# A change to a kernel

A Trainium2 kernel in Tile. Each change is traced through the code before it is run; then its result is given, and at the end why.

## The inputs

From the reference program:

~~~python
kernel_name = 'mk_flamingo_gated_d4_seqx_r8_0dbdb7'
~~~

The reference program's inputs, by name, type and shape:

~~~text
x: float32 [2, 256, 256]
ctx_2048: float32 [2, 512, 256]
mask_BxS2_bk0: bool [2, 512]
g_xattn: float32 [4]
g_ffn: float32 [4]
L0_ffn_W_up: float32 [1024, 256]
L0_ffn_W_gate: float32 [1024, 256]
L0_ffn_W_down: float32 [256, 1024]
L1_xattn_Wq: float32 [256, 2048]
L1_xattn_Wk: float32 [256, 2048]
L1_xattn_Wv: float32 [256, 2048]
L1_xattn_Wo: float32 [2048, 256]
L1_ffn_w_gate_up: float32 [2048, 256]
L1_ffn_w_down: float32 [256, 1024]
L2_xattn_Wq: float32 [256, 256]
L2_xattn_Wg: float32 [256, 256]
L2_xattn_bg: float32 [256]
L2_xattn_Wkv: float32 [512, 256]
L2_xattn_Wo: float32 [256, 256]
L2_ffn_router_w: float32 [256, 8]
L2_ffn_gate_w: float32 [8, 256, 512]
L2_ffn_up_w: float32 [8, 256, 512]
L2_ffn_down_w: float32 [8, 512, 256]
L3_ffn_router: float32 [256, 8]
L3_ffn_w_up_gate: float32 [8, 256, 352]
L3_ffn_w_down: float32 [8, 176, 256]
L3_ffn_shared_w_up_gate: float32 [256, 1408]
L3_ffn_shared_w_down: float32 [704, 256]
~~~

## The kernel

This version passes the check below. Parts that the changes do not touch are left out, as marked.

~~~python
from collections import deque
from contextlib import ExitStack
from functools import partial
import concourse.bass as bass
import concourse.tile as tile
from concourse import mybir
from concourse.masks import make_identity
from concourse._compat import with_exitstack
F32 = mybir.dt.float32
F32R = mybir.dt.float32r
I32 = mybir.dt.int32
U8 = mybir.dt.uint8
AF = mybir.ActivationFunctionType
ALU = mybir.AluOpType
AX = mybir.AxisListType
P = 128
NT = 4
D = 256
T = NT * P
B = 2
M = 512
E = 8
WCOLS = 2048
WBUFS = 8
SLOTS = 12
BLK = 32
Q4, Q2 = 11, 15
QUADS = 6
CAP = 160
J = 704
JCH = [(i * P, min(P, J - i * P)) for i in range(6)]
FCH = [(i * P, P) for i in range(8)]
ICH2 = [(i * P, P) for i in range(4)]
ICH3 = [(0, 88), (88, 88)]
@with_exitstack
def flamingo(ctx: ExitStack, tc: tile.TileContext, a: dict, out: bass.AP):
    nc = tc.nc
    def pool(name, bufs, space=None):
        kw = {} if space is None else {"space": space}
        return ctx.enter_context(tc.tile_pool(name=name, bufs=bufs, **kw))
    const = pool("const", 1)
    q4 = pool("q4", Q4)
# ... lines 43 to 49 stand in the diff
    ctxT = const.tile([P, 2, B * M], F32, name="ctxT")
    graw = const.tile([P, 8], F32, name="graw")
    def load_context(queue, tile, b):
        if tile is ctx_nat:
            queue.dma_start(ctx_nat[:, b], a["ctx"][b * M : (b + 1) * M, :].rearrange("(h p r) d -> p h (r d)", p=P, r=2))
        else:
            queue.dma_start(ctxT[:, :, b * M : (b + 1) * M],
                            a["ctxT"][:, b * M : (b + 1) * M].rearrange("(k p) m -> p k m", p=P))
    def load_x(queue, b):
        queue.dma_start(x[:, 2 * b : 2 * b + 2, :], a["x"][b * 256 : (b + 1) * 256, :].rearrange("(n p) d -> p n d", p=P))
    load_x(nc.sync, 0)
    load_context(nc.scalar, ctx_nat, 0)
    load_context(nc.sync, ctxT, 0)
    load_x(nc.scalar, 1)
    load_context(nc.sync, ctx_nat, 1)
    nc.scalar.dma_start(graw[:, 0:4], a["g_xattn"].partition_broadcast(P))
    nc.scalar.dma_start(graw[:, 4:8], a["g_ffn"].partition_broadcast(P))
    load_context(nc.sync, ctxT, 1)
    slab = const.tile([P, SLOTS, WCOLS], F32, name="slab")
    def load(i, name):
        rows, cols = a[name].shape
        nc.sync.dma_start(slab[0:rows, i, 0:cols], a[name])
        return slab[0:rows, i, 0:cols]
    def load_group(g):
        w = slab[:, 2 * g : 2 * g + 2, :].rearrange("p s c -> p (s c)")
        nc.sync.dma_start(w, a["l1_all"][g])
        return ([w[:, i * 1024 : (i + 1) * 1024].rearrange("p (k c) -> p k c", k=2) for i in range(3)]
                + [w[:, 3072:4096].rearrange("p (h d) -> p h d", d=D)])
    l0_w = [load(10, "l0_up"), load(11, "l0_gate"), load(4, "l0_down")]
    l1_w = [load_group(0), load_group(1)]
    mask_words = const.tile([P, B * M // 4], I32, name="mask_words")
    nc.sync.dma_start(mask_words, a["mask"].partition_broadcast(P))
    mask_u8 = mask_words.bitcast(U8)
    bg = const.tile([P, 2], F32, name="bg")
    nc.sync.dma_start(bg, a["bg"])
    router2 = const.tile([P, 2, E], F32, name="router2")
    nc.sync.dma_start(router2, a["router2"].rearrange("(k p) e -> p k e", p=P))
    router3 = const.tile([P, 2, E], F32, name="router3")
    nc.sync.dma_start(router3, a["router3"].rearrange("(k p) e -> p k e", p=P))
    woT2 = const.tile([P, 2, D], F32, name="woT2")
    nc.sync.dma_start(woT2, a["woT2"].rearrange("(k p) e -> p k e", p=P))
    ident = const.tile([P, P], F32, name="ident")
    make_identity(nc, ident)
    ones = const.tile([P, P], F32, name="ones")
    nc.gpsimd.memset(ones, 1.0)
    before = const.tile([P, P], F32, name="before")
    nc.gpsimd.affine_select(out=before, in_=ones, compare_op=ALU.is_gt, fill=0.0, base=0,
                            pattern=[[1, P]], channel_multiplier=-1)
    same_head = const.tile([P, 8, 16], F32, name="same_head")
    blk = [[-16, 8], [0, 16]]
    nc.gpsimd.affine_select(out=same_head, in_=ones.rearrange("p (h c) -> p h c", c=16), compare_op=ALU.is_ge,
                            fill=0.0, base=0, pattern=blk, channel_multiplier=1)
    nc.gpsimd.affine_select(out=same_head, in_=same_head, compare_op=ALU.is_ge, fill=0.0, base=15,
                            pattern=[[16, 8], [0, 16]], channel_multiplier=-1)
    same_flat = same_head.rearrange("p h c -> p (h c)")
    par = const.tile([P, 2], F32, name="par")
    for i in range(2):
        nc.vector.reduce_sum(par[:, i : i + 1], same_head[:, i::2, 0], axis=AX.X)
    eps_ln = const.tile([P, 1], F32, name="eps_ln")
    nc.gpsimd.memset(eps_ln, 1e-5)
    less_half = const.tile([P, 1], F32, name="less_half")
    nc.gpsimd.memset(less_half, -0.5)
    eps_z = const.tile([P, 1], F32, name="eps_z")
    nc.gpsimd.memset(eps_z, 1e-6)
    rev = const.tile([P, NT, E], F32, name="rev")
    for e in range(E):
        nc.gpsimd.memset(rev[:, :, e : e + 1], float(E - e))
    base3 = const.tile([P, NT, E], F32, name="base3")
    for e in range(E):
        last_const = nc.gpsimd.memset(base3[:, :, e : e + 1], float(CAP * e))
    dram = pool("slots", 1, bass.MemoryType.DRAM)
    xg = dram.tile([E * CAP, D], F32, name="xg")
# ... lines 122 to 127 left out
    turn = [0]
    def evict(dst, src):
        turn[0] ^= 1
        if turn[0]:
# ... lines 132 to 135 left out
    def later(fn, lag=2):
        pending.append(fn)
        while len(pending) > lag:
            pending.popleft()()
    def flush():
        while pending:
            pending.popleft()()
    def norm_tile(n, xn, root=False):
        st = small.tile([P, 6], F32, tag="st", name="st", bufs=4)
        mv = small.tile([P, 2], F32, tag="mv", name="mv", bufs=4)
        rstd = small.tile([P, 1], F32, tag="rstd", name="rstd", bufs=4)
        nc.vector.bn_stats(st, x[:, n, :])
        nc.vector.bn_aggr(mv, st)
        if root:
            nc.scalar.activation(rstd, mv[:, 1:2], AF.Sqrt, bias=eps_ln)
            nc.vector.reciprocal(rstd, rstd)
        else:
            nc.gpsimd.tensor_tensor(rstd, mv[:, 1:2], eps_ln, ALU.add)
            nc.gpsimd.tensor_tensor(rstd, rstd, less_half, ALU.pow)
        nc.vector.tensor_scalar(xn[:, n, :], x[:, n, :], mv[:, 0:1], rstd, ALU.subtract, ALU.mult)
    def norm_tiles(take):
        xn = q4.tile([P, NT, D], F32, tag="q4", name="xn")
        for n in range(NT):
            norm_tile(n, xn)
            tr = ps_tr.tile([P, 2, P], F32, tag="tr", name="tr")
            for k in range(2):
                nc.tensor.transpose(tr[:, k, :], xn[:, n, k * P : (k + 1) * P], ident)
            take(n, tr)
        return xn
    def normed_T(keep=False):
        xT = q4.tile([P, 2, T], F32, tag="q4", name="xT")
        xn = norm_tiles(lambda n, tr: nc.scalar.copy(xT[:, :, n * P : (n + 1) * P], tr))
        return (xn, xT) if keep else xT
    def by_batch(chunks, split=2):
        for b in range(B):
            for ci in range(split):
                yield ci, chunks[ci], slice(b * 256, (b + 1) * 256)
        for ci in range(split, len(chunks)):
            yield ci, chunks[ci], slice(0, T)
    def mm(shape=None):
        return ps_mm.tile(shape or [P, 512], F32, tag="mm", name="mm")
    def chain(dst, pairs):
        for i, (lhsT, rhs) in enumerate(pairs):
            nc.tensor.matmul(dst, lhsT=lhsT, rhs=rhs, start=(i == 0), stop=(i == len(pairs) - 1))
    def add_to_x(n, acc, scalar, cols=slice(0, D)):
        return nc.vector.scalar_tensor_tensor(x[:, n, cols], acc, scalar, x[:, n, cols], ALU.mult, ALU.add)
    def behind(i, j, reason):
        tc.add_manual_dep(i.ins, j.ins.name, mybir.DependencyInfo(
            mybir.DependencyClass.NoSync, mybir.DependencyReason.DATA), reason=reason)
    def softmax_rows(scores, total):
        nmax = small.tile([P, 1], F32, tag="nmax", name="nmax")
        nc.vector.reduce_max(nmax, scores, axis=AX.X, negate=True)
        pr = q2.tile([P, M], F32, tag="q2", name="prob")
        nc.scalar.activation(pr, scores, AF.Exp, bias=nmax, accum_out=total)
        return pr
    def hidden(xT, chunks, act_w, lin_w, hT):
        ps = {}
        for ci, (off, sz), ts in by_batch(chunks):
            if ci not in ps:
                ps[ci] = mm(), mm()
            pa, pb = ps[ci]
            for w, p in ((act_w, pa), (lin_w, pb)):
                chain(p[:sz, ts], [(w(k, off, sz), xT[:, k, ts]) for k in range(2)])
            if ts.stop == T:
                s = q2.tile([P, T], F32, tag="q2", name="silu")
                nc.scalar.activation(s[:sz, :], pa[:sz, :], AF.Silu)
                nc.vector.tensor_mul(hT[ci // 2][:sz, ci % 2, :], s[:sz, :], pb[:sz, :])
    def down(hT, chunks, w, scalar):
        for n in range(NT):
            acc = ps_acc.tile([P, D], F32, tag="acc", name="acc")
            chain(acc, [(hT[ci // 2][:sz, ci % 2, n * P : (n + 1) * P], w(ci, sz)) for ci, (_, sz) in enumerate(chunks)])
            add_to_x(n, acc, scalar(n))
    def ternary_sum(w, last):
        part = small.tile([P, 1], F32, tag="tq", name="tq_part")
        i = nc.vector.tensor_reduce(part, w, AX.X, ALU.add, apply_absolute_value=True)
# ... lines 211 to 223 stand in the diff
            wi = w[:, i * 1024 : (i + 1) * 1024]
            t = q4.tile([P, 1024], F32, tag="q4", name="tern")
            nc.gpsimd.tensor_scalar(t, wi, sc[:, 2:3], None, ALU.is_lt)
            signs.append(q4.tile([P, 1024], F32R, tag="q4", name="signs"))
            nc.vector.scalar_tensor_tensor(signs[-1], wi, sc[:, 1:2], t, ALU.is_gt, ALU.subtract)
        return sc[:, 0:1]
    signs = []
    def halves(hi, lo, v):
        top = q2.tile([P, T], F32, tag="q2", name="top")
        nc.vector.tensor_scalar(top.bitcast(I32), v.bitcast(I32), -4096, None, ALU.bitwise_and)
        nc.scalar.copy(hi, top)
        nc.gpsimd.tensor_sub(lo, v, top)
    all_r = const.tile([P, D], F32, name="all_r")
    all_t = const.tile([P, D], F32, name="all_t")
    nc.gpsimd.memset(all_r, 0.0)
    nc.gpsimd.memset(all_t, 0.0)
    xn = q4.tile([P, NT, D], F32, tag="q4", name="xn")
    qm = slab[:, 5, :].rearrange("p (n i d) -> p n i d", n=NT, i=2)
    for n in range(NT):
        norm_tile(n, xn, root=True)
        for i in range(2):
            nc.vector.tensor_scalar(qm[:, n, i, :], xn[:, n, :], par[:, i : i + 1], 0.25, ALU.mult, ALU.mult)
    nc.scalar.activation(tg, graw, AF.Tanh)
    vo = slab[:, 6:8, :].rearrange("p s (x h i c) -> p s x h i c", x=4, i=2, c=32)
    ctxT_rows = ctxT.rearrange("p k (b i r) -> p k b i r", b=B, r=2)
    for i in range(2):
        nc.vector.memset(vo[:, :, :, :, i, 16 - 16 * i : 32 - 16 * i], 1.0)
    for b in range(B):
        for c in range(4):
            rows = ctxT_rows[:, c % 2, b, :, c // 2].rearrange("p (h i c) -> p h i c", i=2, c=16)
            for i in range(2):
                j = nc.gpsimd.tensor_copy(vo[:, b, c, :, i, 16 * i : 16 * i + 16], rows[:, :, i, :])
                behind(j, last_const, "the constants do not wait for a load")
    swap = const.tile([P, P], F32, name="swap")
    id4, sw4 = (t.rearrange("p (j w c) -> p j w c", j=4, w=2) for t in (ident, swap))
    for w in range(2):
# ... lines 260 to 279 stand in the diff
    def l0_values(b, hf, i, half, es, acc, mixed):
        for k in range(2):
# ... lines 282 to 288 stand in the diff
        if half:
            for m, t in enumerate(mixed):
                ours = par[:, (i + m) % 2 : (i + m) % 2 + 1]
                if i == 0:
                    nc.vector.tensor_scalar_mul(t, acc, ours)
                else:
                    nc.vector.scalar_tensor_tensor(t, acc, ours, t, ALU.mult, ALU.add)
# ... lines 296 to 313 stand in the diff
            for half in range(2):
                b, hf = n // 2, n % 2
                es = l0_scores(b, hf, i, half)
                yield partial(l0_values, b, hf, i, half, es, acc, mixed)
    finish = None
    for n in range(NT):
        both = q2.tile([P, 2, D], F32, tag="q2", name="mixed")
        mixed = [both[:, m, :] for m in range(2)]
        part = ternary_sum(l0_w[n], ends) if n < 3 else None
        for step, values in enumerate(quarter(n, mixed, part)):
            flush()
            later(values)
            if step == 1 and finish:
                finish()
        finish = lambda n=n, mixed=mixed, part=part: l0_finish(n // 2, n % 2, mixed, part)
    flush()
# ... lines 330 to 335 stand in the diff
        for mt in range(8):
            p = mm()
            chain(p, [(ctxT[:, k, mt * P : (mt + 1) * P], l1_w[g][2][:, k, :])
                      for k in range(2)])
            nc.scalar.copy(v[:, mt, :], p)
        return v
    def l1_keys_of(h):
        kT = q4.tile([P, B * M], F32, tag="q4", name="kT")
        for b in range(B):
            p = mm()
            chain(p, [(l1_w[h // 4][1][:, k, (h % 4) * HD : (h % 4 + 1) * HD], ctxT[:, k, b * M : (b + 1) * M])
                      for k in range(2)])
            nc.scalar.copy(kT[:, b * M : (b + 1) * M], p)
        return kT
    v_next = l1_values_of(0)
    def transposed(pr, dst, view=None):
        tr = ps_tr.tile([P, 4, P], F32, tag="tr", name="tr")
        for c in range(4):
            nc.tensor.transpose(tr[:, c, :], pr[:, c * P : (c + 1) * P] if view is None else view(pr, c), ident)
        evict(dst, tr)
    def dense_ffn(layer, act, lin, dn):
        xT = normed_T()
        aw = act.rearrange("p (k e) -> p k e", k=2)
        lw = lin.rearrange("p (k e) -> p k e", k=2)
        dw = dn.rearrange("p (c d) -> p c d", d=D)
        hT = [q4.tile([P, 2, T], F32, tag="q4", name="hT") for _ in range(4)]
        hidden(xT, FCH, lambda k, o, s: aw[:, k, o : o + s], lambda k, o, s: lw[:, k, o : o + s], hT)
        down(hT, FCH, lambda c, s: dw[:, c, :], lambda n: gf(layer))
    def ternary_ffn():
        xs = [q4.tile([P, 2, T], F32R, tag="q4", name="xs") for _ in range(2)]
        def split(n, tr):
            cols = slice(n * P, (n + 1) * P)
            top = q1.tile([P, 2, P], F32, tag="q1", name="topx")
            nc.vector.tensor_scalar(top.bitcast(I32), tr.bitcast(I32), -4096, None, ALU.bitwise_and)
            nc.scalar.copy(xs[0][:, :, cols], top)
            nc.vector.tensor_sub(xs[1][:, :, cols], tr, top)
        norm_tiles(split)
        s2 = small.tile([P, 1], F32, tag="s2", name="s2", bufs=1)
        nc.vector.tensor_mul(s2, scales[1], scales[2])
        nc.vector.tensor_mul(s2, s2, gf(0))
        outs = [ps_acc.tile([P, T], F32, tag="acc", name="outT") for _ in range(2)]
        def l0_down(c, h):
            w = signs[4 + c // 4].rearrange("p (c d) -> p c d", d=D)[:, c % 4, :]
            for dh in range(2):
                for i in range(2):
                    nc.tensor.matmul(outs[dh], lhsT=w[:, dh * P : (dh + 1) * P], rhs=h[:, i, :],
                                     start=(c == 0 and i == 0), stop=(c == 7 and i == 1))
        ps = {}
        for c, _, ts in by_batch(FCH):
            if c not in ps:
                ps[c] = mm(), mm()
            for w, p in zip((0, 2), ps[c]):
                chain(p[:, ts], [(signs[w + k][:, c * P : (c + 1) * P], h[:, k, ts]) for k in range(2) for h in xs])
            if ts.stop == T:
                s = q2.tile([P, T], F32, tag="q2", name="silu")
                nc.scalar.activation(s, ps[c][0], AF.Silu, scale=scales[0])
                nc.vector.tensor_mul(s, s, ps[c][1])
                h = q4.tile([P, 2, T], F32R, tag="q4", name="hT")
                halves(h[:, 0, :], h[:, 1, :], s)
                later(lambda c=c, h=h: l0_down(c, h), 1)
        flush()
        for dh in range(2):
            p = outs[dh]
            o = q2.tile([P, T], F32, tag="q2", name="o0")
            nc.scalar.copy(o, p)
            tr = ps_tr.tile([P, NT, P], F32, tag="tr", name="tr")
            for n in range(NT):
                nc.tensor.transpose(tr[:, n, :], o[:, n * P : (n + 1) * P], ident)
            cols = x[:, :, dh * P : (dh + 1) * P]
            nc.vector.scalar_tensor_tensor(cols, tr, s2, cols, ALU.mult, ALU.add)
    ternary_ffn()
    l1_w += [load_group(2), load_group(3)]
    keys = deque(l1_keys_of(h) for h in range(2))
    xT = normed_T()
    def l1_scores(b, qT, kT):
        cols = slice(b * 256, (b + 1) * 256)
        es = []
        for half in range(2):
# ... lines 414 to 417 left out
            e = q2.tile([P, 2, D], F32, tag="q2", name="e1")
            nc.scalar.activation(e, s, AF.Exp)
            es.append(e)
        t = q2.tile([P, 2, D], F32, tag="q2", name="t1")
        nc.vector.tensor_add(t, es[0], es[1])
        nc.vector.tensor_add(t[:, 0, :], t[:, 0, :], t[:, 1, :])
        return es, t
    def l1_attend(b, hl, v, es, t, oT):
        acc = ps_acc.tile([P, 2, D], F32, tag="acc", name="acc")
        chain(acc[:, 0, :], [(v[:, b * 4 + c, hl * HD : (hl + 1) * HD], es[c // 2][:, c % 2, :]) for c in range(4)])
        chain(acc[:, 1, :], [(ones, t[:, 0, :])])
        r = q1.tile([P, D], F32, tag="q1", name="r1")
        nc.vector.reciprocal(r, acc[:, 1, :])
# ... lines 431 to 433 left out
    def l1_out(g, oTs):
        wo = l1_w[g][3]
        for n in range(NT):
            acc = ps_acc.tile([P, D], F32, tag="acc", name="acc")
# ... lines 438 to 444 left out
    for g in range(4):
        v, oTs = v_next, []
        for hl in range(4):
            h = 4 * g + hl
            kT = keys.popleft()
            qT = q2.tile([P, T], F32, tag="q2", name="qT")
# ... lines 451 to 453 left out
            oT = q2.tile([P, T], F32, tag="q2", name="oT")
            oTs.append(oT)
            for b in range(B):
                es, t = l1_scores(b, qT, kT)
                later(lambda b=b, hl=hl, v=v, es=es, t=t, oT=oT: l1_attend(b, hl, v, es, t, oT), 1)
            if h < 14:
                keys.append(l1_keys_of(h + 2))
# ... lines 461 to 472 left out
    own = small.tile([P, QUADS], F32, tag="own", name="own", bufs=1)
    own_i = small.tile([P, QUADS], I32, tag="own_i", name="own_i", bufs=1)
    nc.gpsimd.iota(own_i, pattern=[[P, QUADS]], base=0, channel_multiplier=1)
    nc.vector.tensor_copy(own, own_i)
    upto = small.tile([P, E, E], F32, tag="upto", name="upto", bufs=1)
    nc.vector.tensor_tensor(upto, iota[:, 0:E].unsqueeze(1).to_broadcast([P, E, E]),
                            iota[:, 0:E].unsqueeze(2).to_broadcast([P, E, E]), ALU.is_le)
    near = small.tile([P, E], F32, tag="near", name="near", bufs=1)
    far = small.tile([P, E], F32, tag="far", name="far", bufs=1)
    nc.vector.tensor_copy(near, iota[:, 0:512:64])
    nc.vector.tensor_scalar(far, near, -1.0, 448.0, ALU.mult, ALU.add)
# ... lines 484 to 497 left out
    def feature_map(dst, z):
        t = q2.tile(list(z.shape), F32, tag="q2", name="fm")
        nc.vector.tensor_scalar_min(t, z, 0.0)
        nc.scalar.activation(t, t, AF.Exp)
        nc.vector.scalar_tensor_tensor(dst, z, 0.0, t, ALU.max, ALU.add)
    k2 = [q4.tile([P, 4, D], F32, tag="q4", name="k2") for _ in range(B)]
    v2 = [q4.tile([P, 3, 2, P + 1], F32, tag="q4", name="v2") for _ in range(3)]
# ... lines 505 to 511 left out
    kv = q2.tile([P, B, 2, P], F32, tag="q2", name="kv")
    ks = q2.tile([P, B, 2, P], F32, tag="q2", name="ks")
    for b in range(B):
        for dh in range(2):
            p = ps_acc.tile([P, D], F32, tag="acc", name="acc")
# ... lines 517 to 531 left out
    for b in range(B):
# ... lines 533 to 537 left out
        for dh in range(2):
# ... lines 539 to 544 left out
            nc.vector.reciprocal(z, z)
            nc.vector.tensor_mul(gate2[:, dh, cols], gate2[:, dh, cols], z)
        for n in range(2 * b, 2 * b + 2):
            acc = ps_acc.tile([P, D], F32, tag="acc", name="acc")
# ... lines 549 to 551 left out
    def router_logits(xT, router):
        p = ps_acc.tile([P, NT, E], F32, tag="acc", name="acc")
# ... lines 554 to 556 left out
    def ranks(hot, counts=None):
        if counts is not None:
            c = mm([P, NT, E])
            chain(c, [(ones, hot)])
            nc.vector.reduce_sum(counts, c.rearrange("p n e -> p e n"), axis=AX.X)
        p = ps_acc.tile([P, NT, E], F32, tag="acc", name="acc")
        nc.tensor.matmul(p, lhsT=before, rhs=hot, start=True, stop=False)
        for i in range(1, NT):
            nc.tensor.matmul(p[:, i:, :], lhsT=ones, rhs=hot[:, 0 : NT - i, :], start=False, stop=(i == NT - 1))
        return p
    def rtile(shape=(P, NT, E)):
        return small.tile(list(shape), F32, tag=f"r{len(shape)}", name="route", bufs=12)
# ... lines 569 to 582 left out
    nc.scalar.activation(prob, p, AF.Exp, scale=-1.0)
    nc.vector.tensor_scalar_add(prob, prob, 1.0)
    nc.vector.reciprocal(prob, prob)
    top, hot = first_max(prob)
    def etile(n=E):
        return small.tile([P, E] if n == E else [P, n], F32, tag=f"e{n}", name="experts", bufs=4 if n == E else 1)
# ... lines 589 to 596 left out
    nc.vector.tensor_tensor(cum, upto, nb.unsqueeze(1).to_broadcast([P, E, E]), ALU.mult)
# ... lines 598 to 600 left out
    nc.vector.scalar_tensor_tensor(nb, nb, float(BLK), far, ALU.mult, ALU.add)
    t, u = rtile(), rtile()
    nc.vector.tensor_scalar(t, place[:, 0:NT, :], 64.0, None, ALU.is_ge)
    nc.vector.tensor_tensor(t, t, nb.unsqueeze(1).to_broadcast([P, NT, E]), ALU.mult)
    nc.vector.tensor_tensor(u, place[:, 0:NT, :], near.unsqueeze(1).to_broadcast([P, NT, E]), ALU.add)
# ... lines 606 to 610 left out
    for n in range(NT):
        g = q4.tile([P, SL], F32, tag="q4", name="there")
        nc.vector.tensor_scalar(g, iota, slot[:, n : n + 1], None, ALU.is_equal)
        there.append(g)
# ... lines 615 to 619 left out
    owner_i = small.tile([P, E], I32, tag="owner_i", name="owner_i", bufs=1)
    nc.vector.tensor_scalar(owner_i, owner, float(E - 1), None, ALU.min)
    _, owners = nc.values_load_multi_w_load_instructions(
        owner_i[0:1, :], engines=[mybir.EngineType.SP], min_val=0, max_val=E - 1,
        skip_runtime_bounds_check_because="a count, cut at 7")
    diag = q2.tile([P, NT, P], F32, tag="q2", name="diag")
    nc.vector.tensor_tensor(diag, ident.unsqueeze(1).to_broadcast([P, NT, P]),
                            slot.unsqueeze(2).to_broadcast([P, NT, P]), ALU.mult)
    c2 = const.tile([P, NT], F32, name="c2")
    nc.vector.tensor_scalar_mul(c2, top, gf(2))
    xsT = [q4.tile([P, SL], F32, tag="q4", name="xsT") for _ in range(2)]
# ... lines 631 to 636 left out
    row = q2.tile([P, T], F32, tag="q2", name="row")
    p = mm()
    chain(p, [(ones, diag.rearrange("p n t -> p (n t)"))])
# ... lines 640 to 642 left out
    def l2_up(q):
        pa, pb = mm(), mm()
        for w, ps in ((0, pa), (1, pb)):
            for k in range(2):
                for j in range(4):
                    nc.tensor.matmul(ps[j * BLK : (j + 1) * BLK, :], lhsT=xsT[k][:, (4 * q + j) * BLK : (4 * q + j + 1) * BLK],
                                     rhs=gu2[:, home(q, j), w, k, :],
                                     start=(k == 0), stop=(k == 1))
        if q < 4:
            for i in (2 * q, 2 * q + 1):
                nc.sync.dma_start(slab[:, 4 + i, :], a["l2_gu_all"][bass.ds(owners[i], 1), :, :].rearrange("e p c -> (e p) c"))
        s = q2.tile([P, T], F32, tag="q2", name="silu")
        nc.scalar.activation(s, pa, AF.Silu)
        h = q2.tile([P, T], F32, tag="q2", name="h2")
        nc.vector.tensor_mul(h, s, pb)
        return h
    def l2_turn(h):
        hT = q2.tile([P, 4, P], F32, tag="q2", name="hT2")
        transposed(h, hT)
        return hT
    def l2_down(q, hT):
        acc = ps_tr.tile([P, D], F32, tag="tr", name="acc2")
# ... lines 665 to 669 left out
        if q < 4:
            for i in (2 * q, 2 * q + 1):
                nc.sync.dma_start(dn2[:, i, :, :].rearrange("p c d -> p (c d)"),
                                  a["l2_dn_all"][bass.ds(owners[i], 1), :, :].rearrange("e p c -> (e p) c"))
# ... lines 674 to 676 left out
    def l2_back(q, o, y):
        back = q2.tile([P, T], F32, tag="q2", name="back")
        nc.vector.tensor_scalar(back, row, own[:, q : q + 1], None, ALU.is_equal)
        for n in range(NT):
            i = nc.tensor.matmul(y[n // 2][:, n % 2, :], lhsT=back[:, n * P : (n + 1) * P], rhs=o,
                                 start=(q == 0 and n % 2 == 0), stop=(q == QUADS - 1 and n % 2 == 1))
            if n % 2:
                behind(i, first, "the bank's marks are cleared first")
            first = i
    y = [ps_acc.tile([P, 2, D], F32, tag="acc", name="y2") for _ in range(2)]
# ... lines 687 to 708 left out
    nc.vector.tensor_scalar(fill.rearrange("p b m -> p (b m)"), mask_u8, -1.0, 1e30, ALU.add, ALU.mult)
    gvalid = const.tile([P, B], F32, name="gvalid")
    nc.vector.reduce_max(gvalid, mask16, axis=AX.X)
    nc.vector.tensor_scalar(gvalid, gvalid, 16.0, gx(3), ALU.mult, ALU.mult)
    xT = normed_T()
    def l3_scores(n):
# ... lines 715 to 717 left out
        s = q2.tile([P, M], F32, tag="q2", name="s3")
        nc.vector.tensor_mul(s, p, mask16[:, b, :])
        nc.vector.tensor_add(s, s, fill[:, b, :])
        total = small.tile([P, 1], F32, tag="tot", name="tot")
        pr = softmax_rows(s, total)
        r = small.tile([P, 1], F32, tag="rtot", name="rtot")
        nc.vector.reciprocal(r, total)
        nc.vector.tensor_mul(r, r, gvalid[:, b : b + 1])
        return pr, r
    def l3_values(n, pr, r):
        b = n // 2
        pT = q2.tile([P, 4, P], F32, tag="q2", name="pT")
        transposed(pr, pT, lambda t, c: t.rearrange("p (h i r) -> p h i r", h=2, r=2)[:, c // 2, :, c % 2])
        acc = ps_acc.tile([P, D], F32, tag="acc", name="acc")
        chain(acc, [(pT[:, c, :], ctx_nat[:, b, c // 2, (c % 2) * D : (c % 2 + 1) * D]) for c in range(4)])
# ... lines 733 to 743 left out
    nc.vector.tensor_scalar(rest, hot1, -1.0, 1.0, ALU.mult, ALU.add)
    nc.vector.tensor_mul(rest, rest, lg)
    nc.vector.scalar_tensor_tensor(rest, hot1, -3.0e38, rest, ALU.mult, ALU.add)
# ... lines 747 to 751 left out
    nc.vector.scalar_tensor_tensor(near, place, float(CAP - 1), base3, ALU.min, ALU.add)
# ... lines 753 to 756 left out
    for k, hot in enumerate((hot1, hot2)):
# ... lines 758 to 764 left out
        nc.vector.scalar_tensor_tensor(g, kept[:, k, :], -4096.0, s, ALU.mult, ALU.add)
        nc.vector.tensor_scalar_add(goes[:, k, :], g, 4096.0)
    sent = []
    for n in range(NT):
        for k in range(2):
            i = nc.gpsimd.indirect_dma_start(
                out=xg, out_offset=bass.IndirectOffsetOnAxis(ap=goes[:, k, n : n + 1], axis=0),
                in_=xn[:, n, :], in_offset=None, bounds_check=E * CAP - 1, oob_is_err=False)
            for other in sent:
                tc.declare_no_dep(i.ins, other.ins, reason="disjoint rows")
            sent.append(i)
    hS = [q4.tile([P, 2, T], F32, tag="q4", name="hS") for _ in range(3)]
# ... lines 777 to 779 left out
    nc.scalar.activation(w2_, w2_, AF.Exp)
    nc.vector.tensor_scalar_add(w1, w2_, 1.0)
    nc.vector.reciprocal(w1, w1)
# ... lines 783 to 788 left out
    for g in range(5):
        t = q2.tile([P, 2, D], F32, tag="q2", name="xg_sb")
        back = nc.sync.dma_start(t, xg_rows[g])
        for i in sent:
            tc.add_manual_dep(back.ins, i.ins.name, mybir.DependencyInfo(mybir.DependencyClass.Sync, mybir.DependencyReason.DATA),
                              reason="rows of every scatter are read")
        tr = ps_tr.tile([P, 4, P], F32, tag="tr", name="tr")
        for k in range(2):
            for r in range(2):
                nc.tensor.transpose(tr[:, 2 * k + r, :], t[:, r, k * P : (k + 1) * P], ident)
        evict(xgT[:, :, g * 2 * P : (g + 1) * 2 * P], tr.rearrange("p (k r) s -> p k (r s)", k=2))
    def l3_hidden(e):
# ... lines 801 to 806 left out
        s = q2.tile([88, 2, CAP], F32, tag="q2", name="silu3")
        nc.scalar.activation(s, pa, AF.Silu)
        hT = q2.tile([88, 2, CAP], F32, tag="q2", name="hT3")
        nc.vector.tensor_mul(hT, s, pb)
        return hT
    def l3_down(e, hT):
        dw = dn3[e // 4].rearrange("p (e c d) -> p e c d", e=4, d=D)[:, e % 4]
        acc = ps_acc.tile([80, 2, D], F32, tag="acc", name="acc")
        for h in range(2):
            chain(acc[:, h, :], [(hT[:, c, h * 80 : h * 80 + 80], dw[:, c, :]) for c in range(2)])
        o = q2.tile([80, 2, D], F32, tag="q2", name="o3")
# ... lines 818 to 824 left out
    for n in range(NT):
        o = q2.tile([P, 2, D], F32, tag="q2", name="o3g")
        for k in range(2):
            nc.gpsimd.indirect_dma_start(
                out=o[:, k, :], out_offset=None, in_=og,
                in_offset=bass.IndirectOffsetOnAxis(ap=slots[:, k, n : n + 1], axis=0))
# ... lines 831 to 833 left out
    off = small.tile([P, 2], F32, tag="off", name="off", bufs=1)
    nc.vector.tensor_reduce(off[:, 0:1], all_t, AX.X, ALU.max)
    nc.vector.reciprocal(off[:, 0:1], off[:, 0:1])
# ... lines 837 to 841 left out
    good = ps_acc.tile([P, D], F32, tag="acc", name="good")
    nc.tensor.matmul(good[:, 0:1], lhsT=ones, rhs=off[:, 0:1], start=True, stop=True)
    bad = small.tile([P, 1], I32, tag="bad", name="bad", bufs=1)
    nc.vector.tensor_scalar(bad, good[:, 0:1], float(P), None, ALU.is_lt)
    return nc.values_load(bad[0:1, 0:1], min_val=0, max_val=1, skip_runtime_bounds_check_because="a comparison's result is 0 or 1")
@with_exitstack
def general(ctx: ExitStack, tc: tile.TileContext, a: dict, out: bass.AP):
    nc = tc.nc
    def pool(name, bufs, space=None):
        kw = {} if space is None else {"space": space}
        return ctx.enter_context(tc.tile_pool(name=name, bufs=bufs, **kw))
# ... lines 853 to 858 left out
    ps_mm = pool("ps_mm", 4, bass.MemoryType.PSUM)
    ps_tr = pool("ps_tr", 2, bass.MemoryType.PSUM)
    ps_acc = pool("ps_acc", 2, bass.MemoryType.PSUM)
    x = const.tile([P, NT, D], F32, name="x")
    nc.sync.dma_start(x, a["x"].rearrange("(n p) d -> p n d", p=P))
    ctx_nat = const.tile([P, B, 2, 2 * D], F32, name="ctx_nat")
    nc.sync.dma_start(
        ctx_nat.rearrange("p b h c -> p (b h) c"),
# ... lines 867 to 891 left out
    def load_more():
        while len(tiles) < len(order):
# ... lines 894 to 902 left out
            rows, cols = a[nm].shape
# ... lines 904 to 907 left out
            else:
                assert cols <= WCOLS
                w = wpool.tile([rows, cols], F32, tag="w", name=nm)
# ... lines 911 to 918 left out
    ones = const.tile([P, P], F32, name="ones")
    nc.gpsimd.memset(ones, 1.0)
    before = const.tile([P, P], F32, name="before")
    nc.gpsimd.affine_select(out=before, in_=ones, compare_op=ALU.is_gt, fill=0.0, base=0,
# ... lines 923 to 925 left out
    nc.gpsimd.affine_select(out=same_head, in_=ones.rearrange("p (h c) -> p h c", c=16), compare_op=ALU.is_ge,
# ... lines 927 to 945 left out
    turn = [0]
    def evict(dst, src):
        turn[0] ^= 1
        if turn[0]:
# ... lines 950 to 953 left out
    def later(fn, lag=2):
        pending.append(fn)
# ... lines 956 to 960 left out
    def layernorm():
        st = small.tile([P, NT, 6], F32, tag="st", name="st", bufs=2)
        mv = small.tile([P, NT, 2], F32, tag="mv", name="mv", bufs=2)
        rstd = small.tile([P, NT], F32, tag="rstd", name="rstd", bufs=2)
        xn = xnp.tile([P, NT, D], F32, tag="xn", name="xn", bufs=1)
# ... lines 966 to 969 left out
        nc.vector.reciprocal(rstd, rstd)
        for n in range(NT):
            nc.vector.tensor_scalar(xn[:, n, :], x[:, n, :], mv[:, n, 0:1], rstd[:, n : n + 1],
                                    ALU.subtract, ALU.mult)
        return xn
    def normed_T():
        xn = layernorm()
        xT = xnp.tile([P, 2, T], F32, tag="xT", name="xT")
        for k in range(2):
            tr = ps_tr.tile([P, NT, P], F32, tag="tr", name="tr")
            for n in range(NT):
                nc.tensor.transpose(tr[:, n, :], xn[:, n, k * P : (k + 1) * P], ident)
            evict(xT[:, k, :], tr.rearrange("p n t -> p (n t)"))
# ... lines 983 to 988 left out
    def add_to_x(n, acc, scalar, cols=slice(0, D)):
        nc.vector.scalar_tensor_tensor(x[:, n, cols], acc, scalar, x[:, n, cols], ALU.mult, ALU.add)
    def softmax_rows(scores, total):
        nmax = small.tile([P, 1], F32, tag="nmax", name="nmax")
        nc.vector.reduce_max(nmax, scores, axis=AX.X, negate=True)
        pr = work.tile([P, M], F32, tag="prob", name="prob", bufs=4)
        nc.scalar.activation(pr, scores, AF.Exp, bias=nmax, accum_out=total)
        return pr
    def hidden(xT, chunks, act_w, lin_w, hT):
        for ci, (off, sz) in enumerate(chunks):
# ... lines 999 to 1001 left out
            s = work.tile([P, T], F32, tag="silu", name="silu", bufs=3)
            nc.scalar.activation(s[:sz, :], pa[:sz, :], AF.Silu)
            nc.vector.tensor_mul(hT[:sz, ci, :], s[:sz, :], pb[:sz, :])
    def down(hT, chunks, w, scalar):
        for n in range(NT):
            acc = ps_acc.tile([P, D], F32, tag="acc", name="acc")
            chain(acc, [(hT[:sz, ci, n * P : (n + 1) * P], w(ci, sz)) for ci, (_, sz) in enumerate(chunks)])
# ... lines 1009 to 1014 left out
    def l0_scores(b, tt, h, sums):
        hf, j, i = h // 8, (h % 8) // 2, h % 2
        s = mm()
        nc.tensor.matmul(s, lhsT=qm[32 * j : 32 * j + 32, 2 * b + hf, i, tt * P : (tt + 1) * P],
                         rhs=ctx_nat[32 * j : 32 * j + 32, b, hf, :], start=True, stop=True)
        return softmax_rows(s, sums[:, h : h + 1])
    def transposed(pr, dst, view=None):
        tr = ps_tr.tile([P, 4, P], F32, tag="tr", name="tr")
        for c in range(4):
            nc.tensor.transpose(tr[:, c, :], pr[:, c * P : (c + 1) * P] if view is None else view(pr, c), ident)
        evict(dst, tr)
    def l0_values(b, tt, h, pr, acc):
        pT = work.tile([P, 4, P], F32, tag="pT", name="pT", bufs=2)
# ... lines 1028 to 1030 left out
    def l0_finish(b, tt, sums, acc):
        r = small.tile([P, 16], F32, tag="l0r", name="l0r", bufs=2)
        nc.vector.reciprocal(r, sums)
        aT = work.tile([P, 16, 16], F32, tag="aT", name="aT")
        nc.vector.tensor_tensor(aT, acc.rearrange("p (h c) -> p h c", c=16),
                                r.unsqueeze(2).to_broadcast([P, 16, 16]), ALU.mult)
        def back():
            for hf in range(2):
                tr = ps_tr.tile([P, 4, P], F32, tag="tr", name="tr")
                nc.tensor.transpose(tr[:, 0, :], aT.rearrange("p h c -> p (h c)")[:, hf * P : (hf + 1) * P], ident)
                add_to_x(2 * b + hf, tr[:, 0, :], gx(0), slice(tt * P, (tt + 1) * P))
        later(back)
    def ternary(w):
        part = small.tile([P, 1], F32, tag="tq", name="tq_part")
        nc.vector.tensor_reduce(part, w, AX.X, ALU.add, apply_absolute_value=True)
        tot = mm()
        nc.tensor.matmul(tot[:, 0:1], lhsT=ones, rhs=part, start=True, stop=True)
        sc = small.tile([P, 4], F32, tag="tq_sc", name="tq_sc", bufs=3)
        nc.vector.tensor_scalar(sc[:, 0:1], tot[:, 0:1], 1.0 / (1024 * D), 1e-8, ALU.mult, ALU.add)
        nc.vector.tensor_scalar_mul(sc[:, 1:2], sc[:, 0:1], 0.5)
        nc.vector.tensor_scalar_mul(sc[:, 2:3], sc[:, 0:1], -0.5)
        nc.vector.tensor_scalar_mul(sc[:, 3:4], sc[:, 0:1], -1.0)
        for i in range(2):
            wi = w[:, i * 1024 : (i + 1) * 1024]
            t = work.tile([P, 1024], F32, tag="tern", name="tern")
            nc.vector.tensor_scalar(t, wi, sc[:, 1:2], None, ALU.is_gt)
            nc.vector.scalar_tensor_tensor(t, wi, sc[:, 2:3], t, ALU.is_lt, ALU.subtract)
            nc.vector.scalar_tensor_tensor(t, t, sc[:, 3:4], wi, ALU.mult, ALU.subtract)
            nc.gpsimd.tensor_add(wi, wi, t)
    for b in range(B):
        for tt in range(2):
            sums = small.tile([P, 16], F32, tag="l0s", name="l0s", bufs=2)
            acc = ps_acc.tile([P, D], F32, tag="acc", name="acc")
            for h in range(16):
                pr = l0_scores(b, tt, h, sums)
                later(lambda b=b, tt=tt, h=h, pr=pr, acc=acc: l0_values(b, tt, h, pr, acc))
            later(lambda b=b, tt=tt, sums=sums, acc=acc: l0_finish(b, tt, sums, acc))
# ... lines 1068 to 1100 left out
    def l1_scores(b, qt, qT, kT):
# ... lines 1102 to 1104 left out
        total = small.tile([P, 1], F32, tag="tot", name="tot")
        pr = softmax_rows(s, total)
        r = small.tile([P, 1], F32, tag="rtot", name="rtot")
        nc.vector.reciprocal(r, total)
        nc.gpsimd.tensor_scalar_mul(pr, pr, r)
        return pr
    def l1_attend(b, hl, v, pT, oT):
        acc = ps_acc.tile([P, D], F32, tag="acc", name="acc")
        chain(acc, [(v[:, b * 4 + c, hl * HD : (hl + 1) * HD], pT[:, c, :]) for c in range(4)])
        evict(oT[:, b * 256 : (b + 1) * 256], acc)
    def l1_out(g, oTs):
        wo = tiles[f"l1_wo{g // 2}"].rearrange("p (h d) -> p h d", d=D)
        for n in range(NT):
            acc = ps_acc.tile([P, D], F32, tag="acc", name="acc")
# ... lines 1119 to 1124 left out
    for g in range(4):
        v, oTs = v_next, []
        for hl in range(4):
# ... lines 1128 to 1133 left out
            oT = work.tile([P, T], F32, tag="oT", name="oT", bufs=6)
            oTs.append(oT)
            for b in range(B):
                pT = work.tile([P, 4, 256], F32, tag="pT2", name="pT2", bufs=2)
# ... lines 1138 to 1153 left out
    def feature_map(dst, z):
        t = work.tile([P, T], F32, tag="silu", name="fm", bufs=3)
        t = t[:, 0 : dst.shape[1]]
        nc.vector.tensor_scalar_min(t, z, 0.0)
        nc.scalar.activation(t, t, AF.Exp)
        nc.vector.scalar_tensor_tensor(dst, z, 0.0, t, ALU.max, ALU.add)
# ... lines 1160 to 1169 left out
    for b in range(B):
        for dh in range(2):
            p = ps_acc.tile([P, D], F32, tag="acc", name="acc")
# ... lines 1173 to 1179 left out
    q2 = work.tile([P, 2, T], F32, tag="kT", name="q2")
    gate2 = work.tile([P, 2, T], F32, tag="kT", name="gate2")
    for dh in range(2):
        p = mm()
        chain(p, [(wq2[:, k, dh * P : (dh + 1) * P], xT[:, k, :]) for k in range(2)])
        feature_map(q2[:, dh, :], p)
# ... lines 1186 to 1189 left out
    for b in range(B):
        cols = slice(b * 256, (b + 1) * 256)
        for dh in range(2):
            p = mm([P, 2, 256])
            chain(p[:, 0, :], [(kv[:, b, dh, :], q2[:, dh, cols])])
            chain(p[:, 1, :], [(ks[:, b, dh, :], q2[:, dh, cols])])
            z = work.tile([P, 256], F32, tag="z", name="z")
            nc.vector.tensor_scalar_add(z, p[:, 1, :], 1e-6)
            nc.vector.reciprocal(z, z)
            nc.vector.tensor_mul(z, z, p[:, 0, :])
            nc.vector.tensor_mul(gate2[:, dh, cols], gate2[:, dh, cols], z)
    for n in range(NT):
        acc = ps_acc.tile([P, D], F32, tag="acc", name="acc")
# ... lines 1203 to 1205 left out
    def router_logits(xT, router):
        p = ps_acc.tile([P, NT, E], F32, tag="acc", name="acc")
# ... lines 1208 to 1210 left out
    def rtile(shape=(P, NT, E)):
        return small.tile(list(shape), F32, tag=f"r{len(shape)}", name="route", bufs=12)
# ... lines 1213 to 1226 left out
    nc.scalar.activation(prob, p, AF.Exp, scale=-1.0)
    nc.vector.tensor_scalar_add(prob, prob, 1.0)
    nc.vector.reciprocal(prob, prob)
    top, hot = first_max(prob)
    c2 = const.tile([P, NT, E], F32, name="c2")
    nc.vector.tensor_tensor(c2, hot, wide(top), ALU.mult)
# ... lines 1233 to 1248 left out
    nc.vector.tensor_scalar(fill.rearrange("p b m -> p (b m)"), mask_u8, -1.0, 1e30, ALU.add, ALU.mult)
    gvalid = const.tile([P, B], F32, name="gvalid")
    nc.vector.reduce_max(gvalid, mask16, axis=AX.X)
    nc.vector.tensor_scalar(gvalid, gvalid, 16.0, gx(3), ALU.mult, ALU.mult)
    xT = normed_T()
    def l3_scores(n):
# ... lines 1255 to 1257 left out
        s = work.tile([P, M], F32, tag="silu", name="s3", bufs=3)
        nc.vector.tensor_mul(s, p, mask16[:, b, :])
        nc.vector.tensor_add(s, s, fill[:, b, :])
        total = small.tile([P, 1], F32, tag="tot", name="tot")
        pr = softmax_rows(s, total)
        r = small.tile([P, 1], F32, tag="rtot", name="rtot")
        nc.vector.reciprocal(r, total)
        nc.vector.tensor_mul(r, r, gvalid[:, b : b + 1])
        return pr, r
    def l3_values(n, pr, r):
        b = n // 2
        pT = work.tile([P, 4, P], F32, tag="pT", name="pT", bufs=2)
        transposed(pr, pT, lambda t, c: t.rearrange("p (h i r) -> p h i r", h=2, r=2)[:, c // 2, :, c % 2])
        acc = ps_acc.tile([P, D], F32, tag="acc", name="acc")
        chain(acc, [(pT[:, c, :], ctx_nat[:, b, c // 2, (c % 2) * D : (c % 2 + 1) * D]) for c in range(4)])
# ... lines 1273 to 1286 left out
    nc.vector.tensor_scalar(rest, hot1, -1.0, 1.0, ALU.mult, ALU.add)
    nc.vector.tensor_mul(rest, rest, lg)
    nc.vector.scalar_tensor_tensor(rest, hot1, -3.0e38, rest, ALU.mult, ALU.add)
# ... lines 1290 to 1292 left out
    nc.scalar.activation(w2_, w2_, AF.Exp)
    nc.vector.tensor_scalar_add(w1, w2_, 1.0)
    nc.vector.reciprocal(w1, w1)
# ... lines 1296 to 1298 left out
    place = ps_acc.tile([P, NT, E], F32, tag="acc", name="acc")
    for n in range(NT):
        chain(place[:, n, :], [(ones, sel[:, i, :]) for i in range(n)] + [(before, sel[:, n, :])])
    c3 = const.tile([P, NT, E], F32, name="c3")
    nc.vector.tensor_tensor(c3, hot1, wide(w1), ALU.mult)
    nc.vector.tensor_tensor(hot2, hot2, wide(w2_), ALU.mult)
    nc.vector.tensor_add(c3, c3, hot2)
    nc.vector.scalar_tensor_tensor(c3, place, float(CAP), c3, ALU.is_lt, ALU.mult)
# ... lines 1307 to 1381 left out
~~~

## The check

Each version is built for the chip and then run in the instruction-level simulator with its race detector on. The run must end, and the outputs must be finite and agree with the reference within bounds. A version can fail by a data race, a semaphore race, a deadlock, NaN or inf, wrong values, a read of memory that it has not written, or a refusal by the build. The simulator fills memory that was never written with NaN and refuses most reads of bytes that still belong to an earlier tile. Tile gives a tile its slot at its first write; tiles of one tag take their slots in the order in which the code first writes them, while other ready work may be reordered; a deadlock over slots is found when the kernel is built.

## Change 1, to the kernel above

~~~diff
--- before.py
+++ after.py
@@ -43,7 +43,6 @@
     q2 = pool("q2", Q2)
     q1 = pool("q1", 4)
     small = pool("small", 6)
-    ps_tr = pool("ps_tr", 2, bass.MemoryType.PSUM)
     ps_acc = pool("ps_acc", 2, bass.MemoryType.PSUM)
     x = const.tile([P, NT, D], F32, name="x")
     ctx_nat = const.tile([P, B, 2, 2 * D], F32, name="ctx_nat")
@@ -211,13 +210,10 @@
         for j in last[-1:]:
             behind(i, j, "the attention's evictions go first")
         return part
-    def ternary_signs(w, part, last):
-        tot = ps_tr.tile([P, D], F32, tag="tr", name="tot")
-        i = nc.tensor.matmul(tot[:, 0:1], lhsT=ones, rhs=part, start=True, stop=True)
-        behind(i, last[-1], "one turn of the array's tiling for both")
-        last.append(i)
+    def ternary_signs(w, part, tot):
+        behind(nc.tensor.matmul(tot, lhsT=ones, rhs=part, start=True, stop=True), valued[-1], "with the sums' exchange")
         sc = small.tile([P, 3], F32, tag="tq_sc", name="tq_sc", bufs=3)
-        nc.vector.tensor_scalar(sc[:, 0:1], tot[:, 0:1], 1.0 / (1024 * D), 1e-8, ALU.mult, ALU.add)
+        nc.vector.tensor_scalar(sc[:, 0:1], tot, 1.0 / (1024 * D), 1e-8, ALU.mult, ALU.add)
         nc.vector.tensor_scalar_mul(sc[:, 1:2], sc[:, 0:1], 0.5)
         nc.vector.tensor_scalar_mul(sc[:, 2:3], sc[:, 0:1], -0.5)
         for i in range(2):
@@ -260,20 +256,20 @@
         nc.vector.tensor_copy(sw4[:, :, w, :], id4[:, :, 1 - w, :])
     scales = []
     l0_psum = ExitStack()
-    banks = l0_psum.enter_context(tc.tile_pool(name="ps_l0", bufs=1, space=bass.MemoryType.PSUM)).tile([P, 4, 2, D], F32, name="banks")
+    ps_l0 = l0_psum.enter_context(tc.tile_pool(name="ps_l0", bufs=6, space=bass.MemoryType.PSUM))
     def l0_scores(b, hf, i, half):
-        es = []
+        ps = [ps_l0.tile([P, 2, D], F32, tag="s0", name="s0") for _ in range(4)]
         for k in range(2):
             c = 2 * half + k
             for j in range(4):
                 rows = slice(32 * j, 32 * j + 32)
-                last = nc.tensor.matmul(banks[:, j, k, :], lhsT=ctx_nat[rows, b, hf, c * P : (c + 1) * P],
+                last = nc.tensor.matmul(ps[j][:, k, :], lhsT=ctx_nat[rows, b, hf, c * P : (c + 1) * P],
                                         rhs=qm[rows, 2 * b + hf, i, :], start=True, stop=True)
-                if j == 0 and valued:
+                if j == 0 and k == 0 and valued:
                     behind(last, valued[-1], "scores and values in turn")
-            for j in range(0, 4, 2):
-                es.append(q2.tile([P, 2, D], F32, tag="q2", name="e0"))
-                nc.scalar.activation(es[-1], banks[:, j : j + 2, k, :], AF.Exp)
+        es = [q2.tile([P, 2, D], F32, tag="q2", name="e0") for _ in range(4)]
+        for j in range(4):
+            nc.scalar.activation(es[j], ps[j], AF.Exp)
         scored.append(last)
         return es
     scored, valued, ends, turned = [], [], [], []
@@ -282,7 +278,7 @@
             c = 2 * half + k
             for j in range(4):
                 last = nc.tensor.matmul(acc[32 * j : 32 * j + 32, :], lhsT=vo[:, b, c, 4 * hf + j, i, :],
-                                        rhs=es[2 * k + j // 2][:, j % 2, :], start=(c == 0), stop=(c == 3))
+                                        rhs=es[j][:, k, :], start=(c == 0), stop=(c == 3))
                 if k == 0 and j == 0:
                     behind(last, scored[-1], "scores and values in turn")
         valued.append(last)
@@ -296,18 +292,18 @@
     def l0_finish(b, hf, mixed, part):
         n = 2 * b + hf
         num, den = mixed
-        p = ps_tr.tile([P, D], F32, tag="tr", name="den")
-        turn = nc.tensor.matmul(p, lhsT=swap, rhs=den, start=True, stop=True)
+        p = ps_acc.tile([P, D + 1], F32, tag="acc", name="den")
+        turn = nc.tensor.matmul(p[:, 0:D], lhsT=swap, rhs=den, start=True, stop=True)
         behind(turn, valued[-1], "scores and values in turn")
         valued.append(turn)
+        if part is not None:
+            scales.append(ternary_signs(l0_w[n], part, p[:, D : D + 1]))
         r = q1.tile([P, D], F32, tag="q1", name="r0")
-        nc.vector.reciprocal(r, p)
+        nc.vector.reciprocal(r, p[:, 0:D])
         nc.gpsimd.tensor_add(all_t, all_t, den)
         nc.gpsimd.tensor_add(all_r, all_r, r)
         nc.vector.tensor_mul(num, num, r)
         ends.append(add_to_x(n, num, gx(0)))
-        if part is not None:
-            scales.append(ternary_signs(l0_w[n], part, valued))
     def quarter(n, mixed, part):
         for i in range(2):
             acc = ps_acc.tile([P, D], F32, tag="acc", name="acc")
@@ -330,6 +326,7 @@
     finish()
     l0_psum.close()
     ps_mm = pool("ps_mm", 4, bass.MemoryType.PSUM)
+    ps_tr = pool("ps_tr", 2, bass.MemoryType.PSUM)
     HD = 128
     def l1_values_of(g):
         v = slab[:, 8 + 2 * (g % 2) : 10 + 2 * (g % 2), :].rearrange("p s (m c) -> p (s m) c", m=4)
~~~

### Trace

**Step 1. The hunks in order.**
- Hunk 1: `ps_tr` (2 PSUM banks, tag "tr") is no longer opened at the top.
- Hunk 2: `ternary_signs` takes `tot` as an argument, drops its "tr" tile and `last.append(i)`, and orders its matmul behind `valued[-1]`.
- Hunk 3: the single 4-bank tile `banks` becomes pool `ps_l0`, `bufs=6`, tag "s0", four `[P, 2, D]` tiles per call. The `behind` edge is set only at `k == 0`. The four Exp activations move behind both `k` trips, one per `j`.
- Hunk 4: `l0_values` reads `es[j][:, k, :]`.
- Hunk 5: `den` becomes `[P, D + 1]` in `ps_acc`, tag "acc". `ternary_signs` moves ahead of the reciprocal and writes column 256.
- Hunk 6: `ps_tr` opens after `l0_psum.close()` and `ps_mm`.

**Step 2. PSUM space.** An "s0" tile is 2 × 256 × 4 = 2048 bytes, one bank. During layer 0: `ps_acc` 2 + `ps_l0` 6 = 8 banks. Afterwards: `ps_acc` 2 + `ps_mm` 4 + `ps_tr` 2 = 8. The Trainium skill, "PSUM — Partial Sum Buffer", gives 8 banks of 2 KiB per partition. `den` is 257 × 4 = 1028 bytes, and tag "acc" already holds `[P, T]` tiles of 2048 bytes. Both phases fit exactly.

**Step 3. Is `ps_tr` used before it exists?** Its printed users are `norm_tiles`, `transposed`, `ternary_ffn`, `l2_down` and the layer 3 loop, all called after the new line. Layer 0 calls only `norm_tile(n, xn, root=True)`, which touches no PSUM. `valued` is bound before `ternary_signs` is first called. Lines 122 to 135 are left out in part; the printed ones do not name `ps_tr`.

**Step 4. Indices of `es`.** Before, `es[2k + j//2][:, j%2, :]` held exp of score (j, k). Now `ps[j][:, k, :]` holds score (j, k), and `es[j] = exp(ps[j])`. For half 1, k = 1, j = 3: c = 3, written to `ps[3][:, 1, :]`, read as `es[3][:, 1, :]`. Both halves of each bank are written on 128 partitions before the Exp. The second `start=True` clears bits only and nothing accumulates there. The mapping agrees.

**Step 5. Row tiles and banks.** Each row tile `32j` writes its own tile `ps[j]` within a call. Across calls a slot passes to another `j` only after its release, which follows the Exp that read it, itself behind both matmuls. A semaphore therefore separates two row tiles in one bank.

**Step 6. Trace order.** Write Ss for the scores of step s, Vs for its values. The generator runs Ss, then `flush()` runs V(s-1), then `later` queues Vs. For quarter n: S0, V3 of n-1, S1, V0, finish of n-1, S2, V1, S3, V2. The first matmul of each S sits behind `valued[-1]`, the first of each V behind `scored[-1]`. So V0 follows all of S1, S2 follows `turn`, V1 follows all of S2.

**Step 7. Do six "s0" slots suffice?** S0 takes slots 0 to 3. S1 takes 4 and 5, then needs two of S0's, released by the Exps of S0. Those need only S0's matmuls and q2 slots. At `k == 0` the order j = 0..3 matches the order of `tile()`. No "s0" release depends on a later V, provided q2 has room.

**Step 8. q2 slots.** Live at most: `es` of two steps (8), `mixed` of two quarters (2). The Exps of S2 could add 4 while S0's are unreleased, but S2 follows V0 by its edge. Even 12 + 2 = 14 is under Q2 = 15. No shortage.

**Step 9. Tag "acc", two slots, now with `den`.** Name the tiles A(n, i) and den(n). Slots come at first write, in code order. A(n,0) is first written by V0, A(n,1) by V2, den(n-1) by `turn`. Order: A(0,0), A(0,1), A(1,0), den(0), A(1,1), A(2,0), den(1), and so on.
- A(0,0) takes slot a at V0; released after V1 and its two vector reads.
- A(0,1) takes slot b at V2; released after V3's `scalar_tensor_tensor` reads.
- A(1,0) at V0 of n = 1 takes a, already free.
- den(0) needs b. V3 of n = 0 precedes V0 of n = 1, and its edge goes to S0 of n = 1. Its reads complete `mixed`, which `turn` needs anyway. Slot b frees.
- A(1,1) at V2 needs a or b: A(1,0) frees after V1, which waits on S2, which waits on `turn`, not on A(1,1).
- A(2,0) needs a or b, whichever A(1,1) left; den(0)'s slot is freed by `reciprocal` and the `sc` read.
- Last: `flush()` runs V3 of n = 3, and den(3) takes a freed slot once A(3,1)'s reads have completed `mixed`.

The `tile()` call of A(n,1) comes earlier than its write and claims nothing. There is no cycle here.

**Step 10. Does den's release hang on later work?** Its accessors are `turn`, the `tot` matmul, `tensor_scalar(sc[:, 0:1], tot, ...)` and `reciprocal(r, p[:, 0:D])`. The matmul needs `part` from `ternary_sum`, behind `ends[-1]` where there is one. For n = 2 that is the `add_to_x` of finish(0), long past when finish(2) runs. Tag "tq" has 6 slots for 3 tiles, "tq_sc" 3 for 3, q1 4 slots for 4 `r0` tiles. On q4 the same tiles are written in the same order: `xn`, six `signs` and `tern` tiles that are released after one read, under Q4 = 11. Nothing blocks.

**Step 11. Two groups in den's bank.** `turn` writes columns 0 to 255 with `start=True, stop=True`; the `tot` matmul writes column 256 with the same flags. By the same PSUM page, a first matmul clears the written-bits of the bank but leaves the data, and bytes it does not write stay readable. No later matmul accumulates into `p`, so `p[:, 0:D]` keeps its values. Both matmuls use the full 128-row array, so queue order suffices between them. The reciprocal and the `sc` read are on VectorE; Tile serialises them against TensorE writes to the same bank of one tile, and both are traced after both matmuls. The output starts at byte 1024, inside the bank and 4-byte aligned. For n = 3 column 256 is neither written nor read.

**Step 12. Removed edges.** The `k == 1, j == 0` edge to `valued[-1]` goes, and S2 now follows `turn` instead of the `tot` matmul. These are NoSync ordering edges. The `tot` matmul may fall among score matmuls, but its bank is den's and theirs are "s0" banks. The A tiles take column-tiled writes in their own banks. On reuse of a slot between A and den, the release through VectorE reads orders the writers. The values of `scales` are the same; GpSimd reads only `sc` in SBUF.

**Step 13. Weighing.** Space fits at 8 banks in both phases, indices match, and the slot order of "acc" resolves on the first, middle and last quarters. The riskiest new access is the `tot` matmul into `p[:, D : D + 1]`, sharing a bank with `turn`; `start=True, stop=True` on both, with the readers traced afterwards on the same tile, closes it. The next risk is a slot deadlock on "acc", closed by first-write allocation in step 9. The forecast is a pass.

Verdict before the run: it passes the check (chance of passing: 80 in 100).

### Result

The version passed the check.

## Why change 1 passed

A near version failed with a data race:

~~~text
PsumBankConflict: PSUM bank conflict (core 0): Activation READ(banks_218) and the earlier PE WRITE(banks_218) both use PSUM bank 4, partitions 0-31, and nothing orders them: the earlier instruction is PE instruction #5 and engine Activation is only synchronized with PE instructions through #4.
Prior Instruction I-231 :  PE Matmult out=[dt.float32@banks_218_set+256:[[2048, 128], [1, 256]]] in=[dt.float32@slab_88_set+10240:[[24576, 32], [1, 256]], dt.float32@ctx_nat_77_set+128:[[2048, 32], [1, 128]]] start_tensor_calc=True stop_tensor_calc=True tile_size=(32, 128) tile_position=(0, 0) 
[cut]
~~~

From that version to this one (the hunks that bear on the fault; 5 others are left out):

~~~diff
--- before.py
+++ after.py
@@ -261,24 +257,20 @@
     scales = []
     l0_psum = ExitStack()
-    banks = l0_psum.enter_context(tc.tile_pool(name="ps_l0", bufs=1, space=bass.MemoryType.PSUM)).tile([P, 4, 2, D], F32, name="banks")
+    ps_l0 = l0_psum.enter_context(tc.tile_pool(name="ps_l0", bufs=6, space=bass.MemoryType.PSUM))
     def l0_scores(b, hf, i, half):
-        es = []
+        ps = [ps_l0.tile([P, 2, D], F32, tag="s0", name="s0") for _ in range(4)]
         for k in range(2):
             c = 2 * half + k
             for j in range(4):
                 rows = slice(32 * j, 32 * j + 32)
-                last = nc.tensor.matmul(banks[:, j, k, :], lhsT=ctx_nat[rows, b, hf, c * P : (c + 1) * P],
+                last = nc.tensor.matmul(ps[j][:, k, :], lhsT=ctx_nat[rows, b, hf, c * P : (c + 1) * P],
                                         rhs=qm[rows, 2 * b + hf, i, :], start=True, stop=True)
-                for e in read[1 - k]:
-                    tc.declare_no_dep(last.ins, e.ins, reason="disjoint halves of banks")
-                if j == 0 and valued:
+                if j == 0 and k == 0 and valued:
                     behind(last, valued[-1], "scores and values in turn")
-            read[k].clear()
-            for j in range(0, 4, 2):
-                es.append(q2.tile([P, 2, D], F32, tag="q2", name="e0"))
-                read[k].append(nc.scalar.activation(es[-1], banks[:, j : j + 2, k, :], AF.Exp))
+        es = [q2.tile([P, 2, D], F32, tag="q2", name="e0") for _ in range(4)]
+        for j in range(4):
+            nc.scalar.activation(es[j], ps[j], AF.Exp)
         scored.append(last)
         return es
-    read = [[], []]
     scored, valued, ends, turned = [], [], [], []
     def l0_values(b, hf, i, half, es, acc, mixed):
~~~

The exposed place is the score banks of `l0_scores`. Each `ps[j]` is 2 × 256 × 4 = 2048 bytes, one bank, written by TensorE in two halves and read by ScalarE. The deciding rule comes from the Trainium skill, "PSUM — Partial Sum Buffer": two engines on one bank and quadrant collide even on disjoint columns.

Here `nc.scalar.activation(es[j], ps[j], AF.Exp)` stands after both `k` trips and reads the whole tile, so it depends on both matmuls. A slot of tag "s0" is rewritten only after its release.

The near version kept the Exp inside the `k` loop on one tile `banks` and cut the ordering with `tc.declare_no_dep(last.ins, e.ins, reason="disjoint halves of banks")`. Its message shows I-231, PE instruction #5, writing `banks_218` at offset 256 in bank 4, which is `banks[:, 0, 1, :]`, while Activation was synchronized only through #4. The reader is likely the Exp of `banks[:, 0:2, 0, :]`; its line is cut. The original kernel had the same in-loop Exp without that call, so Tile's ordering of same-bank accesses within a tile protected it. The skill describes such a collision as an error with wrong data on the chip; neither version was run there.

The trace in hindsight. Steps 4 and 5 decided it: both halves precede the Exp, and reuse passes through a release. Neither stated the bank-wide rule that the message shows. Step 9's slot order holds, and the build found no deadlock.

Step 8 holds. For n ≥ 1 the edge at S2 goes to `turn`, which is itself behind V0, so S2 still follows V0, and 12 + 2 = 14 is under 15. Step 6 overstates "The first matmul of each S sits behind `valued[-1]`": `valued` is empty at S0 and S1 of n = 0, so those two get no edge, and S2 of n = 0 follows V0, as no `turn` exists yet. Step 12 overstates "GpSimd reads only `sc`": `nc.gpsimd.tensor_scalar(t, wi, sc[:, 2:3], None, ALU.is_lt)` also reads `wi`, which is in SBUF too. Neither slip changes the verdict.

Step 3 rested on left-out lines 122 to 127 and 132 to 135; the pass settles it. Step 11 rested on Tile's same-bank serialisation, which the run confirms for the simulator only.

To carry over. When a change moves ScalarE reads of matmul results or repacks PSUM tiles, check for each bank that every read is ordered against every TensorE write to that bank and quadrant, disjoint columns included, and that no `declare_no_dep` removes that order.
